# Cross-attention, then a top-two mixture of experts with LoRA-merged weights

A Trainium2 kernel in raw Bass, and a series of changes to it. Each change is traced through the code, then its result is given.

The kernel runs cross-attention over NT = 8 tiles of 128 tokens in a main loop of steps b, then routes each token to two experts and runs the expert tiles in a tail loop of steps i. The tensor engine writes eight PSUM banks, the scalar and vector engines copy them out, GPSIMD masks probabilities and issues indirect DMAs, and the sync engine moves other data. In the main loop bank[6] is shared: columns 0 to 255 take attention output transposes, 256 to 319 the transposed row maxima, and from AUX = 320 on the router logits and the routing counts. Tokens are scattered into xs_dram[g], which is first filled with zeros, and expert outputs are gathered from ys_dram[g]. Every engine runs its own in-order program, and named semaphores such as logits, lg_copied, pos_ready and x1_ready carry the order between engines.

## The inputs

The reference program's inputs, by name, type and shape:

~~~text
x: float32 [8, 128, 256]
ctx_512: float32 [8, 128, 64]
L0_xattn_Wq: float32 [256, 256]
L0_xattn_Wkv_expand: float32 [512, 64]
L0_xattn_Wout: float32 [256, 256]
L0_ffn_gate_weight: float32 [8, 256]
L0_ffn_gate_lora_A: float32 [16, 256]
L0_ffn_gate_lora_B: float32 [8, 16]
L0_ffn_gate_up_proj: float32 [8, 256, 256]
L0_ffn_down_proj: float32 [8, 128, 256]
L0_ffn_gup_lora_A: float32 [8, 16, 256]
L0_ffn_gup_lora_B: float32 [8, 256, 16]
L0_ffn_down_lora_A: float32 [8, 16, 128]
L0_ffn_down_lora_B: float32 [8, 256, 16]
~~~

## The kernel

This version passes the check below. Parts that the changes do not touch are left out, as marked.

~~~python
import concourse.bass as bass
from concourse import mybir
from contextlib import ExitStack
import math
F32 = mybir.dt.float32
F32R = mybir.dt.float32r
I32 = mybir.dt.int32
BF16 = mybir.dt.bfloat16
ALU = mybir.AluOpType
ACT = mybir.ActivationFunctionType
AX = mybir.AxisListType
def cross_attention_moe_kernel(nc, x, ctx_kv, Wq, Wkv, Wout, gate_w, gate_A, gate_B,
                               gate_up, down, gup_A, gup_B, down_A, down_B, out):
    P = 128
    B, S, H = x.shape
    L = ctx_kv.shape[2]
    HD = 16
    NH = H // HD
    E = gate_w.shape[0]
    R = gate_A.shape[0]
    I = down.shape[1]
    HC = H // P
    NT = B
    GT = 4
    NG = NT // GT
    GN = GT * P
    NC = NH // 4
    VW = HD + 1
    SLOTS = ((0, 0, 3), (1, 3, 2), (2, 5, 1))
    KS = 6 * HD
    KM = KS + 3
    SCALE = 0.25
    LORA = 2.0
    EPS = 1e-5
    MASKED = -2.0 ** 127
    ONE_ONE = 1.00193786621093750
    ORDER = (2, 3, 0, 1)
    ROUTER_AT = GT + 1
    TOP = 2
    TILES = TOP * GT + E - 1
    NTL = NG * TILES
    CEILS = GT
    AUX = 320
    HEAD_AT = lambda i: i % HC * (NH // HC) + i // HC
    NM = (HC + 1) * E // 2
    EARLY = 6
    MERGE_BANK = lambda n: (3, 3, 4, 5, 6, 4)[n] if n < EARLY else 4
    MERGE_STEPS = NM - EARLY
    ctx = ExitStack()
    with ctx:
        def sb(name, shape, dt=F32):
            return ctx.enter_context(nc.sbuf_tensor(name, shape, dt))
        def sem(name):
            return ctx.enter_context(nc.semaphore(name))
# ... lines 55 to 86 left out
        with nc.sbuf_tensor("xT_hi", [P, HC, NT * P], F32R) as xT_hi, nc.sbuf_tensor("xT_lo", [P, HC, NT * P], F32R) as xT_lo:
# ... lines 88 to 142 left out
        with nc.sbuf_tensor("upA_bd", [P, E, H], F32) as upA_bd:
# ... lines 144 to 149 left out
        with ExitStack() as early:
            def sbe(name, shape, dt=F32):
                return early.enter_context(nc.sbuf_tensor(name, shape, dt))
# ... lines 153 to 158 left out
        qk_dram = nc.dram_tensor("qk_parts", (2, NT, 3, HD, NH // HC, HC, P), BF16, kind="Internal").ap()
        xs_dram = [nc.dram_tensor(f"x_sorted{g}", (TILES * P, H), F32, kind="Internal").ap() for g in range(NG)]
        ys_dram = [nc.dram_tensor(f"y_sorted{g}", (TILES * P, H), F32, kind="Internal").ap() for g in range(NG)]
        bank = [ctx.enter_context(nc.psum_tensor(f"bank{i}", [P, 512], F32)) for i in range(8)]
        X2_HALF = lambda bk: bk[:, HC * P:2 * HC * P].rearrange("p (a n) -> p a n", a=HC)
        LOGITS = lambda bk, j: bk[:, AUX + j * E:AUX + (j + 1) * E]
        PREFIX = lambda bk: bk[:, AUX + 2 * E:AUX + (2 + GT) * E]
        COUNTS = lambda bk: bk[:, AUX + (2 + GT) * E:AUX + (3 + GT) * E]
        QK_BANK = lambda j: bank[(5, 6, 7, 2)[j]]
        QK_PART = lambda j, t: parts[:, j // HC, t, :, j % HC, :]
# ... lines 169 to 177 left out
        m_loaded = [sem(f"m_loaded{i}") for i in range(2)]
        x_cleared = [sem(f"x_cleared{g}") for g in range(NG)]
        x_scattered = [sem(f"x_scattered{g}") for g in range(NG)]
        xg_loaded = [sem(f"xg_loaded{i}") for i in range(4)]
# ... lines 182 to 184 left out
        def S_(name):
            if name not in made:
                made[name] = sem(name)
            return made[name]
# ... lines 189 to 233 left out
            def load_max(b):
                sp.wait_ge(S_("mT_copied"), b + 1)
                sp.dma_start(q_st[KS:KM, b % 3, :, :], mT[:, :]).then_inc(m_loaded[b % 2], 16)
# ... lines 237 to 255 left out
            def store_tile(n):
                g, i = divmod(n, TILES)
                sp.wait_ge(S_("y_ready"), n + 1)
                sp.dma_start(ys_dram[g][i * P:(i + 1) * P, :], y_s[:, n % 4, :]).then_inc(y_stored[g][n % 4], 16)
            def store_out(t):
                sp.wait_ge(S_("out_ready"), t + 1)
                sp.dma_start(out_v[:, t, :], x_sb[:, t, :]).then_inc(S_("stored"), 16)
# ... lines 263 to 272 left out
        def _(pool):
            step = [0]
            def link(ins):
                step[0] += 1
                ins.then_inc(S_("pool_chain"), 1)
                pool.wait_ge(S_("pool_chain"), step[0])
# ... lines 279 to 283 left out
            def k_third_parts(g):
                for i in range(HC):
                    pool.wait_ge(S_("part2"), 4 * g + i + 1)
                    pool.tensor_tensor(QK_PART(ORDER[i], 2), rest[:, i, :].rearrange("p (t n) -> p t n", t=GT),
                                       QK_PART(ORDER[i], 1), ALU.subtract).then_inc(S_("k_part3"), 1)
            def normaliser(which, lo, hi, name, n):
                pool.wait_ge(S_(name), n)
                link(pool.tensor_scalar(var_eps[:, lo:hi], mv[:, which, lo:hi, 1], EPS, None, ALU.add))
                pool.tensor_tensor(rstd[:, which, lo:hi], var_eps[:, lo:hi], minus_half[:, lo:hi], ALU.pow)\
                    .then_inc(S_("rstd1_ready" if which == 0 else "rstd2_ready"), 1)
# ... lines 294 to 318 left out
            pool.memset(ones_b[:, :], 1.0).then_inc(S_("router_consts"), 1)
            pool.iota(choice[:, :], [[1, TOP]], base=0, channel_multiplier=0, allow_small_or_imprecise_dtypes=True)\
                .then_inc(S_("router_consts"), 1)
            pool.iota(ceil_at[:, :], [[P, CEILS]], base=0, channel_multiplier=0, allow_small_or_imprecise_dtypes=True)\
                .then_inc(S_("router_consts"), 1)
            pool.iota(tile_at[:, :], [[P, TILES]], base=0, channel_multiplier=0, allow_small_or_imprecise_dtypes=True)\
                .then_inc(S_("router_consts"), 1)
            link(pool.memset(earlier[:, :, :], 1.0))
            pool.affine_select(out=earlier[:, :, :], in_=earlier[:, :, :], compare_op=ALU.is_ge, fill=0.0,
                               base=-1, pattern=[[1, E], [-1, E]], channel_multiplier=0).then_inc(S_("router_consts"), 1)
            link(pool.memset(less[:, :, :], float(P)))
            pool.affine_select(out=less[:, :, :], in_=less[:, :, :], compare_op=ALU.is_ge, fill=0.0,
                               base=-1, pattern=[[1, E + 1], [-1, E]], channel_multiplier=0).then_inc(S_("router_consts"), 1)
            link(pool.memset(tri_b[:, :], 1.0))
            pool.affine_select(out=tri_b[:, :], in_=tri_b[:, :], compare_op=ALU.is_ge, fill=0.0,
                               base=-1, pattern=[[1, P]], channel_multiplier=-1).then_inc(S_("router_consts"), 1)
            pool.wait_ge(S_("router_consts"), 8)
            def merge_low(n):
                if n == 0:
                    pool.wait_ge(S_("k_written"), 16 * 3 * NG)
                    pool.wait_ge(S_("q_written"), 16 * 3 * NG)
                    pool.wait_ge(S_("k_part3"), 2 * NG)
                    pool.wait_ge(S_("q_part3"), 2 * NG)
                    pool.wait_ge(S_("v_proj"), 2 * NG)
                    pool.wait_ge(S_("q_proj"), 2 * NG)
                pool.wait_ge(S_("highs_ready"), n + 1)
                pool.tensor_tensor(merge_slice(up_lo, dn_lo, n), merge_slice(up_w, dn_w, n),
                                   merge_slice(up_hi, dn_hi, n).bitcast(F32), ALU.subtract).then_inc(S_("lows_ready"), 1)
            def mask_chunk(b, c):
                pool.wait_ge(S_("exp_done"), NC * b + c + 1)
                ch = probsT[:, b % 2, 4 * c:4 * c + 4, :]
                pool.affine_select(out=ch, in_=ch, compare_op=ALU.is_ge, fill=0.0, base=0,
                                   pattern=[[0, 4], [1, P]], channel_multiplier=-1).then_inc(S_("probs_ready"), 1)
            pool.memset(zeros[:, :], 0.0).then_inc(S_("zeros_made"), 1)
            pool.wait_ge(S_("zeros_made"), 1)
            for g in range(NG):
                pool.dma_start(xs_dram[g].rearrange("(t p) h -> p t h", p=P), zeros[:, None, :].to_broadcast([P, TILES, H]))\
                    .then_inc(x_cleared[g], 16)
            def exponential(g):
                pool.wait_ge(S_("gap_ready"), g + 1)
                pool.tensor_tensor(gap_exp[:, :], euler[:, :], gap[:, :], ALU.pow).then_inc(S_("gap_exp_ready"), 1)
            def scatter(g):
                pool.wait_ge(S_("pos_ready"), g + 1)
                pool.wait_ge(x_cleared[g], 16)
                for t in range(GT):
                    for k in range(TOP):
                        pool.indirect_dma_start(
                            xs_dram[g][:, :], bass.IndirectOffsetOnAxis(ap=pos[:, g, k, t:t + 1], axis=0),
                            x2hat[:, g * GT + t, :], None).then_inc(x_scattered[g], 16)
            def gather(g):
                for i in range(4):
                    pool.wait_ge(y_stored[g][i], 16 * len([n for n in range(g * TILES, (g + 1) * TILES) if n % 4 == i]))
                for t in range(GT):
                    for k in range(TOP):
                        pool.indirect_dma_start(
                            y_back[:, g * GT + t, k, :], None, ys_dram[g][:, :],
                            bass.IndirectOffsetOnAxis(ap=pos[:, g, k, t:t + 1], axis=0))\
                            .then_inc(y_gathered[g * GT + t], 16)
            mask_chunk(0, 0)
            mask_chunk(0, 1)
            for b in range(NT + 1):
                if b < NT:
                    mask_chunk(b, 2)
                    mask_chunk(b, 3)
                if b == GT + 2:
                    exponential(0)
                if b == GT + 3:
                    scatter(0)
                if 1 <= b <= NM // 2:
                    merge_low(2 * b - 2)
                    merge_low(2 * b - 1)
                if b >= 1:
                    normaliser(1, b - 1, b, "mv2_ready", b)
                if b + 1 < NT:
                    mask_chunk(b + 1, 0)
                    mask_chunk(b + 1, 1)
            exponential(1)
            scatter(1)
            gather(0)
            gather(1)
        @block.scalar
        def _(act):
            def high(out_, in_, done, scale=1.0):
                act.activation(out_, in_, ACT.Copy, scale=scale).then_inc(S_(done), 1)
            def first_part(g, i):
                j = ORDER[i]
                act.wait_ge(S_("q_proj" if j < HC else "k_proj"), HC * g + j % HC + 1)
                if g:
                    act.wait_ge(S_("q_written" if j < HC else "k_written"), 16 * 3 * g)
                high(QK_PART(j, 0), QK_BANK(j)[:, :].rearrange("p (t n) -> p t n", t=GT), "part1")
            def second_part(g, i):
                act.wait_ge(S_("rest_ready"), 4 * g + i + 1)
                high(QK_PART(ORDER[i], 1), rest[:, i, :].rearrange("p (t n) -> p t n", t=GT), "part2")
            act.wait_ge(S_("wkv_T"), 1)
            high(wkv_hi[:, 0:H].rearrange("p (a d h) -> p a h d", a=HC, d=HD),
                 bank[3][:, 0:H].rearrange("p (a h d) -> p a h d", a=HC, d=HD), "wkv_hi_ready")
            high(wkv_hi[:, H:2 * H], bank[3][:, H:2 * H], "wkv_hi_ready")
            act.wait_ge(S_("wq_T"), 1)
            for ic in range(HC):
                high(wqT_hi[:, ic, :].rearrange("p (a d h) -> p a h d", a=HC, d=HD),
                     bank[2][:, ic * H:(ic + 1) * H].rearrange("p (a h d) -> p a h d", a=HC, d=HD), "wq_hi_ready", SCALE)
            for g in range(NG):
                act.wait_ge(S_("c_T"), g + 1)
                if g:
                    act.wait_ge(S_("v_proj"), 2 * g)
                    act.wait_ge(S_("cT_lo"), g)
                high(cT[:, :], bank[4][:, :], "cT_hi")
                for ic in range(HC):
                    act.wait_ge(S_("x_T"), HC * g + ic + 1)
                    high(xT_hi[:, ic, xT_src(g)], bank[ic][:, :], "xT_hi_ready")
# ... lines 429 to 449 left out
            def merge_high(n):
                act.wait_ge(S_("merged"), n + 1)
                high(merge_slice(up_hi, dn_hi, n), merge_slice(up_w, dn_w, n), "highs_ready")
            def mT_copy(b):
                act.wait_ge(S_("mT_ready"), b + 1)
                if b:
                    act.wait_ge(m_loaded[(b - 1) % 2], 16 * ((b - 1) // 2 + 1))
                act.activation(mT[:, :], bank[6][0:3 * NH, HC * P:HC * P + P // 2].bitcast(BF16), ACT.Copy).then_inc(S_("mT_copied"), 1)
# ... lines 458 to 463 left out
            def x2T_copy(t, bk):
                act.wait_ge(S_("x2_T"), t + 1)
                if t >= 2:
                    act.wait_ge(S_("logits"), t - 1)
                high(x2T[:, t % 2, :, :], X2_HALF(bk), "x2T_copied")
# ... lines 469 to 502 left out
            def tile_x_high(n):
                act.wait_ge(S_("xg_T"), n + 1)
                if n >= 2:
                    act.wait_ge(S_("up_done"), n - 1)
                high(xgT_hi[:, n % 2, :, :], bank[n % 2][:, 0:HC * P].rearrange("p (a n) -> p a n", a=HC), "xg_hi")
# ... lines 508 to 518 left out
            def tile_h_high(n):
                act.wait_ge(S_("h_T"), n + 1)
                if n >= 2:
                    act.wait_ge(S_("down_done"), n - 1)
                high(hT_hi[:, n % 2, :], bank[4 + n % 2][:, 0:P], "hT_hi_ready")
# ... lines 524 to 536 left out
        def _(dve):
            step = [0]
            def link(ins):
                step[0] += 1
                ins.then_inc(S_("dve_chain"), 1)
                dve.wait_ge(S_("dve_chain"), step[0])
            def low(out_, in_, hi, done, scale=1.0):
                dve.scalar_tensor_tensor(out=out_, in0=in_, scalar=scale, in1=hi.bitcast(F32), op0=ALU.mult,
                                         op1=ALU.subtract).then_inc(S_(done), 1)
            def norm_stats(which, t, done):
                link(dve.bn_stats(stats[:, which, t, :], x_sb[:, t, :]))
                dve.bn_aggr(mv[:, which, t, :], stats[:, which, t, :]).then_inc(S_(done), 1)
            def normalise(which, t, out_, done):
                dve.tensor_scalar(out_, x_sb[:, t, :], mv[:, which, t, 0:1], rstd[:, which, t:t + 1],
                                  ALU.subtract, ALU.mult).then_inc(S_(done), 1)
# ... lines 552 to 558 left out
            def group_stats(g):
                dve.wait_ge(ld[f"x{g}"], 16)
                for t in range(g * GT, (g + 1) * GT):
                    norm_stats(0, t, "mv1_ready")
# ... lines 563 to 579 left out
            def q_third_part(g, i):
                dve.wait_ge(S_("part2"), 4 * g + i + 1)
                dve.tensor_tensor(QK_PART(ORDER[i], 2), rest[:, i, :].rearrange("p (t n) -> p t n", t=GT),
                                  QK_PART(ORDER[i], 1), ALU.subtract).then_inc(S_("q_part3"), 1)
# ... lines 584 to 629 left out
            def max_chunk(b, c):
                dve.wait_ge(S_("s_ready"), NC * b + c + 1)
                dve.reduce_max(m_sb[:, b % 2, 4 * c:4 * c + 4], bank[c % 2][:, :].rearrange("p (h n) -> p h n", h=4), AX.X)\
                    .then_inc(S_("max_done"), 1)
            def max_parts(b):
# ... lines 635 to 642 left out
                dve.tensor_tensor(m_parts[:, 2, :], m_rest[:, :], m_parts[:, 1, :], ALU.subtract)\
                    .then_inc(S_("m_parts_ready"), 1)
            def copy_logits(t, bk, j):
                dve.wait_ge(S_("logits"), t + 1)
                dve.tensor_copy(lg_all[:, t, :], LOGITS(bk, j)).then_inc(S_("lg_copied"), 1)
            def route_rank(g):
                lg = lg_all[:, g * GT:(g + 1) * GT, :]
                other = lg[:, :, None, :].to_broadcast([P, GT, E, E])
                mine = lg[:, :, :, None].to_broadcast([P, GT, E, E])
                flat = lambda a: a.rearrange("p t e -> p (t e)")
                dve.wait_ge(S_("lg_copied"), GT * (g + 1))
                link(dve.tensor_tensor(above[:, :, :, :], other, mine, ALU.is_gt))
                link(dve.tensor_tensor(equal[:, :, :, :], other, mine, ALU.is_equal))
                link(dve.tensor_tensor(equal[:, :, :, :], equal[:, :, :, :],
                                       earlier[:, None, :, :].to_broadcast([P, GT, E, E]), ALU.mult))
                link(dve.tensor_tensor(above[:, :, :, :], above[:, :, :, :], equal[:, :, :, :], ALU.add))
                link(dve.reduce_sum(rank[:, :, :], above[:, :, :, :], AX.X))
                if g:
                    dve.wait_ge(S_("placed"), g)
                dve.tensor_scalar(chosen[:, :, :], rank[:, :, :], TOP - 0.5, None, ALU.is_lt).then_inc(S_("chosen_ready"), 1)
                link(dve.tensor_tensor(pick[:, :, :], flat(rank[:, :, :])[:, None, :].to_broadcast([P, TOP, GT * E]),
                                       choice[:, :, None].to_broadcast([P, TOP, GT * E]), ALU.is_equal))
                link(dve.tensor_tensor(picked[:, :, :], pick[:, :, :],
                                       flat(lg[:, :, :])[:, None, :].to_broadcast([P, TOP, GT * E]), ALU.mult))
                link(dve.reduce_sum(l_top[:, :, :], picked[:, :, :].rearrange("p k (t e) -> p k t e", e=E), AX.X))
                if g:
                    dve.wait_ge(S_("gap_exp_ready"), g)
                dve.tensor_tensor(gap[:, :], l_top[:, 1, :], l_top[:, 0, :], ALU.subtract).then_inc(S_("gap_ready"), 1)
            def route_place(g, bk):
                dve.wait_ge(S_("placed"), g + 1)
                link(dve.tensor_copy(place[:, :], PREFIX(bk)))
                link(dve.tensor_tensor(over[:, :, :], COUNTS(bk)[:, :, None].to_broadcast([P, E, CEILS]),
                                       ceil_at[:, None, :].to_broadcast([P, E, CEILS]), ALU.is_gt))
                link(dve.reduce_sum(n_tiles[:, :], over[:, :, :], AX.X))
                link(dve.tensor_tensor(base_of[:, :, :], n_tiles[:, None, :].to_broadcast([P, E + 1, E]), less[:, :, :], ALU.mult))
                link(dve.reduce_sum(base[:, :], base_of[:, :, :], AX.X))
                link(dve.tensor_tensor(place[:, :].rearrange("p (t e) -> p t e", e=E), place[:, :].rearrange("p (t e) -> p t e", e=E),
                                       base[:, None, 0:E].to_broadcast([P, GT, E]), ALU.add))
                link(dve.tensor_tensor(picked[:, :, :], pick[:, :, :], place[:, None, :].to_broadcast([P, TOP, GT * E]), ALU.mult))
                link(dve.reduce_sum(pos_f[:, :, :], picked[:, :, :].rearrange("p k (t e) -> p k t e", e=E), AX.X))
                dve.tensor_copy(pos[:, g, :, :], pos_f[:, :, :]).then_inc(S_("pos_ready"), 1)
                link(dve.tensor_tensor(begun[:, :, :], base[0:1, None, 1:E].to_broadcast([1, TILES, E - 1]),
                                       tile_at[0:1, :, None].to_broadcast([1, TILES, E - 1]), ALU.is_le))
                link(dve.reduce_sum(expert_f[:, :], begun[:, :, :], AX.X))
                dve.tensor_scalar(expert_at[:, g, 0:TILES], expert_f[:, :], float(H), None, ALU.mult).then_inc(S_("experts_ready"), 1)
            def route_weights(g):
                dve.wait_ge(S_("gap_exp_ready"), g + 1)
                link(dve.tensor_scalar(w_sum[:, :], gap_exp[:, :], 1.0, None, ALU.add))
                link(dve.reciprocal(w_top[:, g, 0, :], w_sum[:, :]))
                link(dve.tensor_tensor(w_top[:, g, 1, :], gap_exp[:, :], w_top[:, g, 0, :], ALU.mult))
            def tile_x_low(n):
                dve.wait_ge(S_("xg_hi"), n + 1)
                low(xgT_lo[:, n % 2, :, :], bank[n % 2][:, 0:HC * P].rearrange("p (a n) -> p a n", a=HC), xgT_hi[:, n % 2, :, :], "xg_lo")
# ... lines 696 to 700 left out
            def tile_h_low(n):
                dve.wait_ge(S_("hT_hi_ready"), n + 1)
                low(hT_lo[:, n % 2, :], bank[4 + n % 2][:, 0:P], hT_hi[:, n % 2, :], "hT_lo_ready")
# ... lines 704 to 712 left out
            max_parts(0)
            max_chunk(1, 0)
            merge(1)
            max_chunk(1, 1)
            merge(2)
            max_chunk(1, 2)
            merge(3)
            max_chunk(1, 3)
            merge(4)
            dve.wait_ge(S_("router_consts"), 8)
            def x2_normalise(t):
                dve.wait_ge(S_("rstd2_ready"), t + 1)
                if t == 0:
                    dve.wait_ge(S_("q_proj"), HC * NG)
                normalise(1, t, x2hat[:, t, :], "x2hat_ready")
            on = bank[5][:, :].rearrange("p (h w) -> p h w", h=NH)
            def softmax_denominators(b):
                dve.wait_ge(S_("on_ready"), b + 1)
                dve.reciprocal(r_den[:, :], on[:, :, HD]).then_inc(S_("r_den_ready"), 1)
            def softmax_divide(b):
                dve.wait_ge(S_("r_den_ready"), b + 1)
                dve.tensor_tensor(o_nat[:, :, :], on[:, :, 0:HD], r_den[:, :, None].to_broadcast([P, NH, HD]), ALU.mult)\
                    .then_inc(S_("o_nat_ready"), 1)
            for b in range(NT + 1):
                if b + 1 < NT:
                    max_parts(b + 1)
                if b == 0:
                    merge(5)
                    q_third_part(1, 2)
                    q_third_part(1, 3)
                if b >= 2:
                    x2_normalise(b - 2)
                if b >= 1:
                    softmax_denominators(b - 1)
                    softmax_divide(b - 1)
                if b < MERGE_STEPS:
                    merge(EARLY + b)
                if b + 2 < NT:
                    max_chunk(b + 2, 0)
                if 1 <= b <= NT:
                    dve.wait_ge(S_("oT_hi_ready"), b)
                    low(oT_lo[:, :, :].rearrange("p a n -> p (a n)"), bank[6][:, 0:HC * P],
                        oT_hi[:, :, :].rearrange("p a n -> p (a n)"), "oT_lo_ready")
                if b >= 2:
                    copy_logits(b - 2, bank[6], 0)
                if b + 2 < NT:
                    max_chunk(b + 2, 1)
                    max_chunk(b + 2, 2)
                if 1 <= b <= NT:
                    t = b - 1
                    dve.wait_ge(S_("o_out"), b)
                    dve.tensor_tensor(x_sb[:, t, :], bank[7][:, 0:H], x_sb[:, t, :], ALU.add).then_inc(S_("x1_ready"), 1)
                    dve.wait_ge(S_("x1_ready"), b)
                    norm_stats(1, t, "mv2_ready")
                if b + 2 < NT:
                    max_chunk(b + 2, 3)
                if b == GT + 1:
                    route_rank(0)
                if b == GT + 2:
                    route_place(0, bank[6])
                    route_weights(0)
            x2_normalise(NT - 1)
            for i in range(-2, NTL + 1):
                if i == 1:
                    dve.wait_ge(S_("x2T_copied"), NT)
                if 0 <= i + 2 < NTL:
                    tile_x_low(i + 2)
                if i == 3:
                    copy_logits(NT - 1, bank[(i + 2) % 2], 0)
                if i == 4:
                    route_rank(1)
                if i == 7:
                    route_place(1, bank[(i + 2) % 2])
                if i == 9:
                    route_weights(1)
                if 0 <= i + 1 < NTL:
                    tile_h(i + 1)
                if 0 <= i < NTL:
                    tile_h_low(i)
                if i in (22, 24, 26, 28):
                    combine((i - 22) // 2)
            for t in range(GT, NT):
                combine(t)
        @block.tensor
        def _(pe):
            def products(out_, pairs, done=None, start=True, stop=True, **kw):
                for i, (a, m) in enumerate(pairs):
                    last = pe.matmul(out_, a, m, start=start and i == 0, stop=stop and i == len(pairs) - 1, **kw)
                if done:
                    last.then_inc(S_(done), 1)
            def transpose_twice(out_, in_):
                pe.transpose(out_[0:L, :], in_, ident[:, :])
                return pe.matmul(out_[L:P, :], in_, ident[:, :], start=True, stop=True)
            pe.wait_ge(S_("ident_made"), 1)
            pe.wait_ge(ld["wkv"], 16)
            for oc in range(2 * HC):
                last = transpose_twice(bank[3][:, oc * P:(oc + 1) * P], wkv_raw[:, oc, :])
            last.then_inc(S_("wkv_T"), 1)
            def context_T(g):
                if g == 0:
                    pe.wait_ge(ld["ctx"], 16)
                else:
                    pe.wait_ge(S_("v_ready"), 2 * g)
                for t in range(GT):
                    last = transpose_twice(bank[4][:, t * P:(t + 1) * P], ctx_sb[:, g * GT + t, :])
                last.then_inc(S_("c_T"), 1)
            def x_T(g):
                pe.wait_ge(S_("xhat_ready"), GT * (g + 1))
                if g:
                    pe.wait_ge(S_("xT_lo_ready"), HC * g)
                for ic in range(HC):
                    for t in range(GT):
# ... lines 825 to 903 left out
                for oc in range(HC):
                    last = pe.transpose(bank[0][:, ic * H + oc * P:ic * H + (oc + 1) * P],
                                        wo_raw[:, oc, ic * P:(ic + 1) * P], ident[:, :])
            last.then_inc(S_("wo_T"), 1)
            for ic in range(HC):
                products(bank[1][:, ic * E:(ic + 1) * E],
                         [(gw_raw[:, ic * P:(ic + 1) * P], ident[0:E, 0:E]), (ga_raw[:, ic * P:(ic + 1) * P], gbT[:, :])],
                         "wr_T" if ic else None)
            q_proj(1)
            def s_chunk(b, c):
                n = NC * b + c
                if c == 0:
                    pe.wait_ge(stack_loaded[b % 3], 16 * 6 * (b // 3 + 1))
                if b == 0 and c == 0:
                    pe.wait_ge(S_("wo_lo_ready"), 1)
                    pe.wait_ge(S_("wr_ready"), 1)
                if n >= 2:
                    pe.wait_ge(S_("max_done"), n - 1)
                pe.matmul(bank[c % 2][:, :], ident_b[:, :], causal[:, :, :].rearrange("p h n -> p (h n)"),
                          start=True, stop=True, skip_group_check=True)
                for j in range(4):
                    h = 4 * c + j
                    last = pe.matmul(bank[c % 2][:, j * P:(j + 1) * P], q_st[0:KS, b % 3, h, :], k_st[0:KS, b % 3, h, :],
                                     start=False, stop=True, skip_group_check=True)
                last.then_inc(S_("s_ready"), 1)
            def sT_chunk(b, c):
                n = NC * b + c
                if c == 0:
                    pe.wait_ge(m_loaded[b % 2], 16 * (b // 2 + 1))
                if n == 1:
                    pe.wait_ge(S_("merged"), 2)
                if n >= 2:
                    pe.wait_ge(S_("exp_done"), n - 1)
                for j in range(4):
                    h = 4 * c + j
                    last = pe.matmul(bank[2 + c % 2][:, j * P:(j + 1) * P], k_st[0:KM, b % 3, h, :], q_st[0:KM, b % 3, h, :],
                                     start=True, stop=True)
                last.then_inc(S_("sT_ready"), 1)
            def max_T(b):
                if b == 0:
                    pe.wait_ge(S_("rest_ready"), 4 * NG)
                if b > 2:
                    pe.wait_ge(S_("oT_lo_ready"), b - 2)
                if b > 3:
                    pe.wait_ge(S_("lg_copied"), b - 3)
                if b == 1:
                    pe.wait_ge(S_("merged"), 5)
                pe.wait_ge(S_("m_parts_ready"), b + 1)
                pe.transpose(bank[6][0:3 * NH, HC * P:HC * P + P // 2].bitcast(BF16), m_parts[:, :, :].rearrange("p t h -> p (t h)"),
                             ident_b[:, :]).then_inc(S_("mT_ready"), 1)
            def router_logits(t, bk, j):
                pe.wait_ge(S_("x2T_copied"), t + 1)
                products(LOGITS(bk, j), [(x2T[:, t % 2, ic, :], wr[:, ic, :]) for ic in range(HC)], "logits")
            def count_chosen(g, bk):
                prefix, counts = PREFIX(bk), COUNTS(bk)
                pe.wait_ge(S_("chosen_ready"), g + 1)
                both = chosen[:, :, :].rearrange("p t e -> p (t e)")
                pe.matmul(prefix, tri_b[:, :], both, start=True, stop=False, skip_group_check=True)
                for t in range(GT - 1):
                    later = GT - 1 - t
                    pe.matmul(prefix[:, (t + 1) * E:].rearrange("p (t e) -> p t e", e=E), ones_b[:, :],
                              chosen[:, t:t + 1, :].to_broadcast([P, later, E]), start=False, stop=t == GT - 2, skip_group_check=True)
                for t in range(GT):
                    last = pe.matmul(counts, ones_b[:, :], chosen[:, t, :], start=t == 0, stop=t == GT - 1, skip_group_check=True)
                last.then_inc(S_("placed"), 1)
            expert_reg = [pe.alloc_register(f"expert{i}") for i in range(TILES)]
            at_expert = {}
            def load_experts(g):
                pe.wait_ge(S_("experts_ready"), g + 1)
                pe.load(expert_reg, expert_at[0:1, g, 0:TILES])
                for i in range(TILES):
                    at_expert[g, i] = pe.snap(expert_reg[i], min_val=0, max_val=(E - 1) * H)
            def tile_x_T(n):
                pe.wait_ge(xg_loaded[n % 4], 16 * (n // 4 + 1))
                if n == 0:
                    pe.wait_ge(S_("max_done"), NC * NT)
                for ic in range(HC):
                    last = pe.transpose(bank[n % 2][:, ic * P:(ic + 1) * P], xg[:, n % 4, ic * P:(ic + 1) * P], ident[:, :])
                last.then_inc(S_("xg_T"), 1)
            def tile_up(n):
                pe.wait_ge(S_("xg_lo"), n + 1)
                if n >= 2:
                    pe.wait_ge(S_("h_ready"), n - 1)
                if n == 0:
                    pe.wait_ge(S_("exp_done"), NC * NT)
                    pe.wait_ge(S_("lows_ready"), NM)
                at = bass.ds(at_expert[divmod(n, TILES)], 2 * I)
                w = lambda a, ic: a[:, ic, :, :].rearrange("p e n -> p (e n)")[:, at]
                products(bank[2 + n % 2][:, 0:2 * I],
                         [(x[:, n % 2, ic, :], w(a, ic)) for ic in range(HC)
                          for x, a in ((xgT_hi, up_hi), (xgT_lo, up_hi), (xgT_hi, up_lo))], "up_done")
            def tile_h_T(n):
                pe.wait_ge(S_("h_ready"), n + 1)
                if n >= 2:
                    pe.wait_ge(S_("hT_lo_ready"), n - 1)
                if n == 0:
                    pe.wait_ge(S_("oT_copied"), NT)
                    pe.wait_ge(S_("o_nat_ready"), NT)
                pe.transpose(bank[4 + n % 2][:, 0:P], h_s[:, n % 2, :], ident[:, :]).then_inc(S_("h_T"), 1)
            def tile_down(n):
                pe.wait_ge(S_("hT_lo_ready"), n + 1)
                if n >= 2:
                    pe.wait_ge(S_("y_ready"), n - 1)
                if n == 0:
                    pe.wait_ge(S_("oT_lo_ready"), NT)
                    pe.wait_ge(S_("x1_ready"), NT)
                    pe.wait_ge(S_("lg_copied"), NT - 1)
                    pe.wait_ge(S_("pos_ready"), 1)
                    pe.wait_ge(S_("x2T_copied"), NT - 1)
                at = bass.ds(at_expert[divmod(n, TILES)], H)
                w = lambda a: a[:, :, :].rearrange("p e n -> p (e n)")[:, at]
                products(bank[6 + n % 2][:, 0:H],
                         [(hT_hi[:, n % 2, :], w(dn_hi)), (hT_lo[:, n % 2, :], w(dn_hi)), (hT_hi[:, n % 2, :], w(dn_lo))], "down_done")
            pe.wait_ge(S_("causal_made"), 1)
            pe.wait_ge(S_("k_ones"), 1)
            pe.wait_ge(S_("v_ones"), 1)
            s_chunk(0, 0)
            s_chunk(0, 1)
            lora_product(1)
            s_chunk(0, 2)
            s_chunk(0, 3)
            lora_product(2)
            s_chunk(1, 0)
            max_T(0)
            s_chunk(1, 1)
            lora_product(3)
            s_chunk(1, 2)
            s_chunk(1, 3)
            lora_product(4)
            sT_chunk(0, 0)
            sT_chunk(0, 1)
            lora_product(5)
            def x2_T(t, bk):
                pe.wait_ge(S_("x2hat_ready"), t + 1)
                if t:
                    pe.wait_ge(S_("x2T_copied"), t)
                for ic in range(HC):
                    last = pe.transpose(X2_HALF(bk)[:, ic, :], x2hat[:, t, ic * P:(ic + 1) * P], ident[:, :])
                last.then_inc(S_("x2_T"), 1)
            for b in range(NT + 1):
                if b < NT:
                    sT_chunk(b, 2)
                    sT_chunk(b, 3)
                if b + 1 < NT:
                    max_T(b + 1)
                if 1 <= b <= NT:
                    pe.wait_ge(S_("oT_copied"), b)
                    if b == 1:
                        pe.wait_ge(S_("merged"), 4)
                    for c in range(4):
                        last = pe.transpose(bank[5][:, c * P:(c + 1) * P], oT_sb[:, c, :], ident[:, :])
                    last.then_inc(S_("on_ready"), 1)
                if b < MERGE_STEPS:
                    lora_product(EARLY + b)
                if b >= 2:
                    x2_T(b - 2, bank[7])
                if b + 2 < NT:
                    s_chunk(b + 2, 0)
                if 1 <= b <= NT:
                    pe.wait_ge(S_("o_nat_ready"), b)
                    pe.wait_ge(S_("mT_copied"), min(b + 2, NT))
                    if b >= 2:
                        pe.wait_ge(S_("oT_lo_ready"), b - 1)
                    if b >= 3:
                        pe.wait_ge(S_("lg_copied"), b - 2)
                    if b == GT + 3:
                        pe.wait_ge(S_("pos_ready"), 1)
                    if b >= 2:
                        router_logits(b - 2, bank[6], 0)
                    if b == GT + 2:
                        count_chosen(0, bank[6])
                    for ic in range(HC):
                        last = pe.transpose(bank[6][:, ic * P:(ic + 1) * P],
                                            o_nat[:, :, :].rearrange("p h d -> p (h d)")[:, ic * P:(ic + 1) * P], ident[:, :])
                    last.then_inc(S_("o_T"), 1)
                if b + 2 < NT:
                    s_chunk(b + 2, 1)
                    s_chunk(b + 2, 2)
                if 1 <= b <= NT:
                    pe.wait_ge(S_("oT_lo_ready"), b)
                    if b >= 2:
                        pe.wait_ge(S_("x2T_copied"), b - 1)
                    products(bank[7][:, 0:H], [(a[:, ic, :], w[:, ic, :]) for ic in range(HC)
                                               for a, w in ((oT_hi, woT_hi), (oT_hi, woT_lo), (oT_lo, woT_hi))], "o_out")
                if b + 2 < NT:
                    s_chunk(b + 2, 3)
                if b + 1 < NT:
                    sT_chunk(b + 1, 0)
                    sT_chunk(b + 1, 1)
                if b < NT:
                    if b < MERGE_STEPS:
                        pe.wait_ge(S_("merged"), EARLY + b + 1)
                    for i in range(NH):
                        if i % 4 == 0:
                            pe.wait_ge(S_("probs_ready"), NC * b + i // 4 + 1)
                        if i == 0 and b:
                            pe.wait_ge(S_("oT_copied"), b)
                        h = HEAD_AT(i)
                        c, j = divmod(h, 4)
                        last = pe.matmul(bank[4][32 * j:32 * j + VW, c * P:(c + 1) * P], v_sb[:, b, h, :],
                                         probsT[:, b % 2, i, :], start=True, stop=True)
                    last.then_inc(S_("pv_done"), 1)
            load_experts(0)
            for i in range(-2, NTL + 1):
                if 0 <= i + 2 < NTL:
                    if i >= 0:
                        pe.wait_ge(S_("xg_lo"), i + 1)
                    if i == 1:
                        x2_T(NT - 1, bank[(i + 2) % 2])
                    if i == 3:
                        pe.wait_ge(S_("x2T_copied"), NT)
                        router_logits(NT - 1, bank[(i + 2) % 2], 0)
                    if i == 5:
                        pe.wait_ge(S_("lg_copied"), NT)
                    if i == 7:
                        count_chosen(1, bank[(i + 2) % 2])
                    if i == 9:
                        pe.wait_ge(S_("pos_ready"), 2)
                    tile_x_T(i + 2)
                if i + 1 == TILES:
                    load_experts(1)
                if 0 <= i + 1 < NTL:
                    tile_up(i + 1)
                if 0 <= i - 1 < NTL:
                    tile_down(i - 1)
                if 0 <= i < NTL:
                    tile_h_T(i)
_INS = ["x", "ctx_512", "L0_xattn_Wq", "L0_xattn_Wkv_expand", "L0_xattn_Wout", "L0_ffn_gate_weight",
        "L0_ffn_gate_lora_A", "L0_ffn_gate_lora_B", "L0_ffn_gate_up_proj", "L0_ffn_down_proj",
        "L0_ffn_gup_lora_A", "L0_ffn_gup_lora_B", "L0_ffn_down_lora_A", "L0_ffn_down_lora_B"]
_OUT = ((8, 128, 256), "float32")
def kernel(**inputs):
    import numpy as _np
    import concourse.bacc as _bacc
    from concourse import mybir as _mybir
    from concourse.bass_utils import run_bass_kernel_spmd as _run
    nc = _bacc.Bacc("TRN2", target_bir_lowering=False, num_devices=1)
    arrays, args = {}, []
    for name in _INS:
        a = _np.ascontiguousarray(inputs[name])
        arrays[f"in_{name}"] = a
        args.append(nc.dram_tensor(f"in_{name}", a.shape, _mybir.dt.from_np(a.dtype), kind="ExternalInput").ap())
    args.append(nc.dram_tensor("out_0", _OUT[0], _mybir.dt.from_np(_np.dtype(_OUT[1])), kind="ExternalOutput").ap())
    cross_attention_moe_kernel(nc, *args)
    r = _run(nc, [arrays], core_ids=[0])
    return r.results[0]["out_0"]
~~~

## The check

Each version is built for the chip and then run in the instruction-level simulator with its race detector on. The run must end, and the outputs must be finite and agree with the reference within bounds. A version can fail by a data race (a PSUM bank conflict among them), a semaphore race, a deadlock, NaN or inf, wrong values, a read of memory that it has not written, or a refusal by the build. The simulator fills memory that was never written with NaN and refuses most reads of bytes that still belong to an earlier tile.

## Change 1, to the kernel above

~~~diff
--- before.py
+++ after.py
@@ -1007,7 +1007,7 @@
                 if n == 0:
                     pe.wait_ge(S_("oT_lo_ready"), NT)
                     pe.wait_ge(S_("x1_ready"), NT)
-                    pe.wait_ge(S_("lg_copied"), NT - 1)
+                    pe.wait_ge(S_("lg_copied"), NT - 2)
                     pe.wait_ge(S_("pos_ready"), 1)
                     pe.wait_ge(S_("x2T_copied"), NT - 1)
                 at = bass.ds(at_expert[divmod(n, TILES)], H)
~~~

In tile_down, the wait on lg_copied made before the first tile is lowered from NT - 1 to NT - 2. Two things are to be checked: whether copy_logits for tile NT - 2 has finished reading bank[6] before tile_down(0) writes it, and whether the x1_ready wait at NT, or another wait ahead of that matmul, orders it after that copy on the vector engine.

On the vector engine `copy_logits(b - 2, bank[6], 0)` runs for b from 2 to 8, so tile 6 is the last one read from bank[6], at b == 8, and it takes lg_copied to 7. `tile_down(0)` writes `bank[6 + n % 2][:, 0:H]`, which is bank[6], columns 0 to 255, while the copy reads from column 320. The bytes differ, yet the Trainium skill's PSUM page makes two engines in one bank and quadrant at once an error, so an order is needed. A count of 6 covers tiles 0 to 5 only.

In step b == 8 the vector program goes on from that copy to the `tensor_tensor` on x_sb that raises x1_ready to 8, and then stops at `dve.wait_ge(S_("x1_ready"), b)`. The same skill page calls the VectorE queue strict FIFO, so the copy has read its columns by then. tile_down(0) waits for x1_ready at 8. It also waits for hT_lo_ready at 1, raised by `tile_h_low(0)`, which lies behind that stop in the vector program. The copy of tile 6 therefore ends before bank[6] is written.

Verdict: it passes the check.

Result: the version passed the check.

## Change 2, on top of change 1

~~~diff
--- before.py
+++ after.py
@@ -359,7 +359,6 @@
                 pool.tensor_tensor(gap_exp[:, :], euler[:, :], gap[:, :], ALU.pow).then_inc(S_("gap_exp_ready"), 1)
             def scatter(g):
                 pool.wait_ge(S_("pos_ready"), g + 1)
-                pool.wait_ge(x_cleared[g], 16)
                 for t in range(GT):
                     for k in range(TOP):
                         pool.indirect_dma_start(
@@ -380,9 +379,9 @@
                 if b < NT:
                     mask_chunk(b, 2)
                     mask_chunk(b, 3)
-                if b == GT + 2:
+                if b == GT + 3:
                     exponential(0)
-                if b == GT + 3:
+                if b == GT + 4:
                     scatter(0)
                 if 1 <= b <= NM // 2:
                     merge_low(2 * b - 2)
@@ -753,8 +752,8 @@
                     dve.wait_ge(S_("oT_hi_ready"), b)
                     low(oT_lo[:, :, :].rearrange("p a n -> p (a n)"), bank[6][:, 0:HC * P],
                         oT_hi[:, :, :].rearrange("p a n -> p (a n)"), "oT_lo_ready")
-                if b >= 2:
-                    copy_logits(b - 2, bank[6], 0)
+                if b >= 3:
+                    copy_logits(b - 3, bank[6], 0)
                 if b + 2 < NT:
                     max_chunk(b + 2, 1)
                     max_chunk(b + 2, 2)
@@ -766,9 +765,9 @@
                     norm_stats(1, t, "mv2_ready")
                 if b + 2 < NT:
                     max_chunk(b + 2, 3)
-                if b == GT + 1:
+                if b == GT + 2:
                     route_rank(0)
-                if b == GT + 2:
+                if b == GT + 3:
                     route_place(0, bank[6])
                     route_weights(0)
             x2_normalise(NT - 1)
@@ -778,7 +777,8 @@
                 if 0 <= i + 2 < NTL:
                     tile_x_low(i + 2)
                 if i == 3:
-                    copy_logits(NT - 1, bank[(i + 2) % 2], 0)
+                    copy_logits(NT - 2, bank[(i + 2) % 2], 0)
+                    copy_logits(NT - 1, bank[(i + 2) % 2], 1)
                 if i == 4:
                     route_rank(1)
                 if i == 7:
@@ -944,8 +944,8 @@
                     pe.wait_ge(S_("rest_ready"), 4 * NG)
                 if b > 2:
                     pe.wait_ge(S_("oT_lo_ready"), b - 2)
-                if b > 3:
-                    pe.wait_ge(S_("lg_copied"), b - 3)
+                if b > 4:
+                    pe.wait_ge(S_("lg_copied"), b - 4)
                 if b == 1:
                     pe.wait_ge(S_("merged"), 5)
                 pe.wait_ge(S_("m_parts_ready"), b + 1)
@@ -1064,13 +1064,13 @@
                     pe.wait_ge(S_("mT_copied"), min(b + 2, NT))
                     if b >= 2:
                         pe.wait_ge(S_("oT_lo_ready"), b - 1)
+                    if b >= 4:
+                        pe.wait_ge(S_("lg_copied"), b - 3)
+                    if b == GT + 4:
+                        pe.wait_ge(S_("pos_ready"), 1)
                     if b >= 3:
-                        pe.wait_ge(S_("lg_copied"), b - 2)
+                        router_logits(b - 3, bank[6], 0)
                     if b == GT + 3:
-                        pe.wait_ge(S_("pos_ready"), 1)
-                    if b >= 2:
-                        router_logits(b - 2, bank[6], 0)
-                    if b == GT + 2:
                         count_chosen(0, bank[6])
                     for ic in range(HC):
                         last = pe.transpose(bank[6][:, ic * P:(ic + 1) * P],
@@ -1112,7 +1112,8 @@
                         x2_T(NT - 1, bank[(i + 2) % 2])
                     if i == 3:
                         pe.wait_ge(S_("x2T_copied"), NT)
-                        router_logits(NT - 1, bank[(i + 2) % 2], 0)
+                        router_logits(NT - 2, bank[(i + 2) % 2], 0)
+                        router_logits(NT - 1, bank[(i + 2) % 2], 1)
                     if i == 5:
                         pe.wait_ge(S_("lg_copied"), NT)
                     if i == 7:
~~~

The change moves the router's logits and the first group's routing one loop step later, computes two tiles' logits in the tail loop, and drops scatter's wait on x_cleared[g]. Two things are to be checked: whether the zero fill of xs_dram[g] has landed before scatter(g) writes rows there, and whether x2T and both LOGITS slots hold tiles NT - 2 and NT - 1 when read.

The zero fill is `pool.dma_start(xs_dram[g]...)` with `.then_inc(x_cleared[g], 16)`, and it covers every row of xs_dram[g]. `scatter(g)` then writes rows of the same tensor by 4 × 2 = 8 `indirect_dma_start` calls from the same engine. The wait left in scatter(0) is pos_ready at 1, which counts the `tensor_copy` into pos in route_place(0) and no DMA completion. The Trainium skill's DMA page states that two DMAs on one engine and queue start in order, but the earlier write need not have landed; the completion semaphore is what orders them. At b == GT + 4 the first indirect write into x_sorted0 is thus unordered with the fill, and a late row of zeros can replace a token's row.

x2T_copy(6) and x2T_copy(7) fill slots 0 and 1 after logits reaches 5 and 6, which router_logits(4) and router_logits(5) supply by b == 8. At i == 3 both tiles use separate LOGITS slots of bank[1], and the copies wait for logits at 7 and 8. That place holds; the two unordered writes to x_sorted0 are a data race.

Verdict: it fails with a data race.

Result: the version failed with a data race.

~~~text
RaceCondition: Single-core race (core 0)
WRITE(x_sorted0) without proper synchronization with prior op WRITE(x_sorted0) that updates x_cleared0 to 16, but this WRITE only waited on x_cleared0 >= 0. Both are SDMA packets (numbered per (queue, engine) ring, over the whole run, in the order their producers registered them): prior is packets on SWDGE queue 0 (qPoolDynamic) engines 0,1,2,3,4,5,6,7,8,9,10,11,12,13,14,15 (#0 on engine 0); current is packet #2 on SWDGE queue 0 (qPoolDynamic) engine 0: same ring (engine 0), but no packet from #0 up to (not including) #2 carries DMB or WB, and a bit on the later packet itself orders nothing be [cut]
[cut]
~~~

## Change 3, to the kernel above

~~~diff
--- before.py
+++ after.py
@@ -778,7 +778,8 @@
                 if 0 <= i + 2 < NTL:
                     tile_x_low(i + 2)
                 if i == 3:
-                    copy_logits(NT - 1, bank[(i + 2) % 2], 0)
+                    copy_logits(NT - 2, bank[(i + 2) % 2], 0)
+                    copy_logits(NT - 1, bank[(i + 2) % 2], 1)
                 if i == 4:
                     route_rank(1)
                 if i == 7:
~~~

On the vector engine, step i == 3 of the tail loop now copies logits for tile NT - 2 from slot 0 and for tile NT - 1 from slot 1. Two things are to be checked: whether router_logits has put each of those tiles' logits in the slot that copy_logits reads, and whether lg_copied reaches NT only when lg_all holds every tile's own logits.

At i == 3 the bank is bank[1]. The tensor engine's one router_logits call there is still `router_logits(NT - 1, bank[(i + 2) % 2], 0)`, so slot 0 holds tile 7. Tile 6's logits went to bank[6] at b == 8. The copy for tile 6 thus fetches tile 7's logits, and the copy for tile 7 fetches slot 1, where `x2_T(NT - 1, ...)` left transposed activations through X2_HALF. Those bytes are written, so the reads raise nothing, but two rows of lg_all are wrong.

The main loop's copies, b from 2 to 8, raise lg_copied to 7 with tile 6 included. The two copies at i == 3 raise it to 8 and 9. `route_rank(1)` waits for `GT * (g + 1)` = 8, which the first of them satisfies, and its first `tensor_tensor` into above reads lg_all for tiles 4 to 7. The write of tile 7's row is not covered. The Trainium skill's VectorE page says program order does not make a same-engine read after write safe.

That page's measurements let an intervening instruction such as that of tile_x_low(6) hide the stale read on a chip; the wrong rows would remain. The data race on lg_all is met at this read, before outputs are compared.

Verdict: it fails with a data race.

Result: the version failed with a data race.

~~~text
RaceCondition: Single-core race (core 0)
READ(lg_all) without proper synchronization with prior op WRITE(lg_all) which is DVE instruction #231, but this READ is only synchronized with DVE instructions through #230.
Prior Instruction I-1710 : DVE TensorCopy wait:S[logits]>=8 out=[dt.float32@lg_all_set+56:[[64, 128], [1, 8]]] in=[dt.float32@bank1_set+328:[[512, 128], [1, 8]]]  update:S[lg_copied]++1
Current Instruction I-1719 : DVE TensorTensor wait:S[lg_copied]>=8 out=[dt.float32@above_set:[[256, 128], [1, 256]]] in=[dt.float32@lg_all_set+32:[[64, 128], [8, 4], [0, 8], [1, 8]], dt.float32@lg_all_set+32:[[64, 128], [1, 32], [0, 8]]] op=AluOpType.is_gt  update:S[dve_chain]++1
~~~

## Change 4, to the kernel above

~~~diff
--- before.py
+++ after.py
@@ -944,8 +944,8 @@
                     pe.wait_ge(S_("rest_ready"), 4 * NG)
                 if b > 2:
                     pe.wait_ge(S_("oT_lo_ready"), b - 2)
-                if b > 3:
-                    pe.wait_ge(S_("lg_copied"), b - 3)
+                if b > 4:
+                    pe.wait_ge(S_("lg_copied"), b - 4)
                 if b == 1:
                     pe.wait_ge(S_("merged"), 5)
                 pe.wait_ge(S_("m_parts_ready"), b + 1)
~~~

In max_T, the wait on lg_copied now begins at b > 4 and asks for b - 4 instead of b - 3. Two things are to be checked: whether the m_parts_ready wait orders the transpose into bank[6] after the copy_logits that the old count covered, and whether the columns that max_T writes are disjoint from those of LOGITS.

The main loop calls `max_T(b + 1)` in step b, so max_T(7) is issued in step 6. The old count of 4 covered copy_logits(3), which the vector engine makes in its step 5; the new count of 3 covers tiles 0 to 2. max_T(7) also waits for m_parts_ready at 8, raised by the last instruction of max_parts(7), which opens vector step 6. Between copy_logits(3) and that point, step 5 holds the `tensor_tensor` that raises x1_ready and `dve.wait_ge(S_("x1_ready"), b)`. The Trainium skill's PSUM page calls the VectorE queue strict FIFO, so the copy has finished. For each b from 4 to 7, copy_logits(b - 4) is in step b - 2 and max_parts(b) in step b - 1, with the same stop between.

max_T writes `bank[6][0:3 * NH, HC * P:HC * P + P // 2]`, which is partitions 0 to 47 and columns 256 to 319. LOGITS slot 0 starts at AUX = 320, so no logit byte is overwritten. The bank is shared, and the m_parts_ready wait keeps the transpose from running while the copy reads it.

Verdict: it passes the check.

Result: the version passed the check.

## Change 5, on top of change 4

~~~diff
--- before.py
+++ after.py
@@ -380,9 +380,9 @@
                 if b < NT:
                     mask_chunk(b, 2)
                     mask_chunk(b, 3)
-                if b == GT + 2:
+                if b == GT + 3:
                     exponential(0)
-                if b == GT + 3:
+                if b == GT + 4:
                     scatter(0)
                 if 1 <= b <= NM // 2:
                     merge_low(2 * b - 2)
@@ -753,8 +753,8 @@
                     dve.wait_ge(S_("oT_hi_ready"), b)
                     low(oT_lo[:, :, :].rearrange("p a n -> p (a n)"), bank[6][:, 0:HC * P],
                         oT_hi[:, :, :].rearrange("p a n -> p (a n)"), "oT_lo_ready")
-                if b >= 2:
-                    copy_logits(b - 2, bank[6], 0)
+                if b >= 3:
+                    copy_logits(b - 3, bank[6], 0)
                 if b + 2 < NT:
                     max_chunk(b + 2, 1)
                     max_chunk(b + 2, 2)
@@ -766,9 +766,9 @@
                     norm_stats(1, t, "mv2_ready")
                 if b + 2 < NT:
                     max_chunk(b + 2, 3)
-                if b == GT + 1:
+                if b == GT + 2:
                     route_rank(0)
-                if b == GT + 2:
+                if b == GT + 3:
                     route_place(0, bank[6])
                     route_weights(0)
             x2_normalise(NT - 1)
@@ -778,7 +778,8 @@
                 if 0 <= i + 2 < NTL:
                     tile_x_low(i + 2)
                 if i == 3:
-                    copy_logits(NT - 1, bank[(i + 2) % 2], 0)
+                    copy_logits(NT - 2, bank[(i + 2) % 2], 0)
+                    copy_logits(NT - 1, bank[(i + 2) % 2], 1)
                 if i == 4:
                     route_rank(1)
                 if i == 7:
@@ -1007,7 +1008,7 @@
                 if n == 0:
                     pe.wait_ge(S_("oT_lo_ready"), NT)
                     pe.wait_ge(S_("x1_ready"), NT)
-                    pe.wait_ge(S_("lg_copied"), NT - 1)
+                    pe.wait_ge(S_("lg_copied"), NT - 2)
                     pe.wait_ge(S_("pos_ready"), 1)
                     pe.wait_ge(S_("x2T_copied"), NT - 1)
                 at = bass.ds(at_expert[divmod(n, TILES)], H)
@@ -1064,13 +1065,13 @@
                     pe.wait_ge(S_("mT_copied"), min(b + 2, NT))
                     if b >= 2:
                         pe.wait_ge(S_("oT_lo_ready"), b - 1)
+                    if b >= 4:
+                        pe.wait_ge(S_("lg_copied"), b - 3)
+                    if b == GT + 4:
+                        pe.wait_ge(S_("pos_ready"), 1)
                     if b >= 3:
-                        pe.wait_ge(S_("lg_copied"), b - 2)
+                        router_logits(b - 3, bank[6], 0)
                     if b == GT + 3:
-                        pe.wait_ge(S_("pos_ready"), 1)
-                    if b >= 2:
-                        router_logits(b - 2, bank[6], 0)
-                    if b == GT + 2:
                         count_chosen(0, bank[6])
                     for ic in range(HC):
                         last = pe.transpose(bank[6][:, ic * P:(ic + 1) * P],
@@ -1112,7 +1113,8 @@
                         x2_T(NT - 1, bank[(i + 2) % 2])
                     if i == 3:
                         pe.wait_ge(S_("x2T_copied"), NT)
-                        router_logits(NT - 1, bank[(i + 2) % 2], 0)
+                        router_logits(NT - 2, bank[(i + 2) % 2], 0)
+                        router_logits(NT - 1, bank[(i + 2) % 2], 1)
                     if i == 5:
                         pe.wait_ge(S_("lg_copied"), NT)
                     if i == 7:
~~~

The change moves router_logits, copy_logits and the first group's routing one loop step later, takes the last two tiles' logits in the tail loop, and lowers tile_down's lg_copied wait. Two things are to be checked: whether each x2T slot is kept until its later router_logits has read it, and whether every use of bank[6] waits for the copy_logits or route_place reads before it.

x2T_copy(t) waits for x2_T at t + 1 and, from t == 2, for logits at t - 1, so slot t % 2 is rewritten only after router_logits(t - 2). That call now sits in tensor step t + 1, ahead of x2_T(t) in step t + 2, so the wait closes no circle. For tile 7, x2_T is at i == 1 and logits reaches 6 with router_logits(5) at b == 8. Slots 0 and 1 keep tiles 6 and 7 for i == 3.

copy_logits(b - 3) runs in step b. In step b, from 4 on, max_T(b + 1) where it exists and router_logits(b - 3) both wait for lg_copied at b - 3, which covers the previous step's copy. count_chosen(0) writes bank[6] at b == 7; route_place(0) raises pos_ready after its linked reads, and b == 8 waits for it before router_logits and the transposes. Six copies, b from 3 to 8, bring lg_copied to 6, the count tile_down(0) asks.

Tiles 6 and 7 are copied from separate slots of bank[1], bringing lg_copied to the 8 that route_rank(1) and the tensor engine at i == 5 require.

Verdict: it passes the check.

Result: the version passed the check.

## Change 6, on top of change 5

~~~diff
--- before.py
+++ after.py
@@ -380,9 +380,9 @@
                 if b < NT:
                     mask_chunk(b, 2)
                     mask_chunk(b, 3)
+                if b == GT + 2:
+                    exponential(0)
                 if b == GT + 3:
-                    exponential(0)
-                if b == GT + 4:
                     scatter(0)
                 if 1 <= b <= NM // 2:
                     merge_low(2 * b - 2)
~~~

On the GPSIMD engine, exponential(0) and scatter(0) each return one loop step earlier, to b == GT + 2 and b == GT + 3. Two things are to be checked: whether gap_ready can reach 1 without any work queued behind exponential(0), such as normaliser at that step, and whether route_place(0) can raise pos_ready without any work queued behind scatter(0).

GT is 4, so exponential(0) stands in GPSIMD step 6 behind mask_chunk(6, 3) and waits for gap_ready at 1, raised by route_rank(0) at the end of vector step 6. That step's x2_normalise(4) asks rstd2_ready at 5, from the normaliser of GPSIMD step 5. Tensor step 6 asks probs_ready up to 28, all from masks ahead of exponential(0). Queued behind it are merge_low, whose lows_ready tile_up(0) asks in the tail; normaliser(1, 5, 6, ...), first asked by x2_normalise(5) in vector step 7; and mask_chunk(7, 0) and (7, 1), asked in tensor step 7. So gap_ready reaches 1 without them.

scatter(0) stands in GPSIMD step 7 behind mask_chunk(7, 3) and waits for pos_ready, raised by route_place(0) in vector step 7. That needs placed at 1 from count_chosen(0) in tensor step 7, which asks chosen_ready from vector step 6. x2_normalise(5) asks rstd2_ready at 6, which the normaliser of GPSIMD step 6 raises ahead of scatter(0). The normaliser behind scatter(0) serves x2_normalise(6) in vector step 8. Neither wait depends on work queued behind it.

Verdict: it passes the check.

Result: the version passed the check.
